# A change to a kernel

A Trainium2 kernel in raw Bass. Each change is traced through the code before it is run; then its result is given, and at the end why.

## The inputs

From the reference program:

~~~python
kernel_name = 'mk_dlrm_tower_d1_rec_r8_ab8b57'
~~~

The reference program's inputs, by name, type and shape:

~~~text
dense_ctx: float32 [1024, 16]
ids: int32 [1024, 26]
tbl_0: float32 [1000, 32]
tbl_1: float32 [12500, 32]
tbl_2: float32 [1250, 32]
tbl_3: float32 [1000, 32]
tbl_4: float32 [125000, 32]
tbl_5: float32 [12500, 32]
tbl_6: float32 [12500, 32]
tbl_7: float32 [1000, 32]
tbl_8: float32 [1000, 32]
tbl_9: float32 [1250, 32]
tbl_10: float32 [12500, 32]
tbl_11: float32 [1000, 32]
tbl_12: float32 [1000, 32]
tbl_13: float32 [1250, 32]
tbl_14: float32 [125000, 32]
tbl_15: float32 [12500, 32]
tbl_16: float32 [1250, 32]
tbl_17: float32 [1000, 32]
tbl_18: float32 [1250, 32]
tbl_19: float32 [12500, 32]
tbl_20: float32 [1250, 32]
tbl_21: float32 [125000, 32]
tbl_22: float32 [12500, 32]
tbl_23: float32 [1000, 32]
tbl_24: float32 [1250, 32]
tbl_25: float32 [125000, 32]
W_top1: float32 [272, 512]
b_top1: float32 [512]
W_top2: float32 [512, 256]
b_top2: float32 [256]
W_top3: float32 [256, 1]
L0_rec_W1: float32 [128, 26, 26]
L0_rec_b1: float32 [128]
L0_rec_W2: float32 [128, 128, 26]
L0_rec_b2: float32 [128]
~~~

## The kernel

This version passes the check below.

~~~python
import concourse.bass as bass
from concourse import mybir
from contextlib import ExitStack
F32 = mybir.dt.float32
I32 = mybir.dt.int32
ALU = mybir.AluOpType
ACT = mybir.ActivationFunctionType
BATCH, FIELDS, K, H = 1024, 26, 32, 128
DENSE, TOP1, TOP2 = 16, 512, 256
P = 128
TILES = BATCH // P
Q = P // K
R = P // Q
HALVES, RH = 2, R // 2
MID0, HIGH0 = 9, 15
LAST0 = 4
MIDS, HIGHS = HIGH0 - MID0, FIELDS - HIGH0
GROUPS = (range(HIGH0, FIELDS), range(MID0, HIGH0), range(LAST0, MID0), range(LAST0))
HOT = (0, 3, 8)
HOT0 = 3
HOT_N = (TILES - HOT0) * R
HOT_CHUNKS = 8
GATHERED = [[f for f in fs if f not in HOT] for fs in GROUPS]
assert HOT0 % 2 and all(fs == list(range(fs[0], fs[-1] + 1)) for fs in GATHERED) and len(HOT) <= HOT0
def triangle(n, first=0):
    return sum(n - a for a in range(first, n))
SMALL_PAIRS = 1 + MID0
HIGH_PAIRS = SMALL_PAIRS + triangle(MID0)
RECT = HIGH_PAIRS + triangle(FIELDS, HIGH0)
MID_PAIRS = RECT + HIGH0 * HIGHS
CORNER = MID_PAIRS + triangle(HIGH0, MID0)
US = CORNER + MID0 * MIDS
def small_at(a):
    return SMALL_PAIRS + sum(MID0 - x for x in range(a))
def mid_at(a):
    return MID_PAIRS + sum(HIGH0 - x for x in range(MID0, a))
def high_at(a):
    return HIGH_PAIRS + sum(FIELDS - x for x in range(HIGH0, a))
def rect_at(x, z):
    return RECT + x * HIGHS + z - HIGH0
def corner_at(s, m):
    return CORNER + s * MIDS + m - MID0
TRIANGLES = ([(a, small_at(a), MID0) for a in range(MID0)]
             + [(a, mid_at(a), HIGH0) for a in range(MID0, HIGH0)]
             + [(a, high_at(a), FIELDS) for a in range(HIGH0, FIELDS)])
ROW0 = (0, rect_at(MID0, HIGH0))
ROWS = (RECT, CORNER - ROW0[1])
ALL_ROWS = sum(ROWS)
COLS = (1 + FIELDS, 1 + HIGH0)
UNIT0 = (0, COLS[0])
SUM_UNITS = sum(COLS)
CROSS_UNIT = SUM_UNITS
CROSS_ROWS = MID0 * HIGHS
CORNER_S = (P - ROWS[1]) // MIDS
REST_UNIT = CROSS_UNIT + 1
REST_ROWS = (MID0 - CORNER_S) * MIDS
UNITS = REST_UNIT + 1
ONES_ROWS = ROWS[1] + CORNER_S * MIDS
SPARE = P - ROWS[1]
def first_row(m):
    return (m - MID0) * HIGHS
def packing():
    many = [m for m in range(MID0, HIGH0) if ROWS[1] - first_row(m) >= SPARE]
    packs = [(many[0], len(many), ROWS[1] - SPARE, ROWS[1], 0, 0)]
    rest = []
    for m in range(MID0, HIGH0):
        end = ROWS[1] - SPARE * (m in many)
        while end > first_row(m):
            rest.append((m, max(first_row(m), end - SPARE), end))
            end = rest[-1][1]
    used = [SPARE] * len(many) + [0] * (MID0 - len(many))
    for m, lo, hi in sorted(rest, key=lambda piece: piece[1] - piece[2]):
        host = next(x for x in range(MID0) if used[x] + hi - lo <= SPARE)
        packs.append((m, 1, lo, hi, host, used[host]))
        used[host] += hi - lo
    return packs, used
PACKS, USED = packing()
def z2_rows(unit):
    if unit < UNIT0[1]:
        return ROWS[0]
    x = unit - UNIT0[1] - 1
    return ROWS[1] + USED[x] if x < MID0 else 0
Z2_UNITS = [[u for u in range(UNIT0[c] + 1, UNIT0[c] + COLS[c]) if z2_rows(u)] for c in (0, 1)]
assert CROSS_ROWS + REST_ROWS <= P
PAIRS = FIELDS * FIELDS
BANK = 512
RPB = (4, 8)
LOOPS = TILES // 2 - 1
FILLS = [(c, r) for b in range(R // 8) for c, r in ((0, 8 * b), (0, 8 * b + 4), (1, 8 * b))]
FILLS[-3:] = FILLS[-1:] + FILLS[-3:-1]
PACKED_FILLS = len(FILLS) - 2
TURNS = -(-UNITS // 4)
assert max(ROWS) <= P and TURNS % 3 == 0 == len(FILLS) % 3
assert max(RPB[c] * COLS[c] * Q for c in (0, 1)) <= BANK and US <= BANK
def weights_of(u):
    if u == CROSS_UNIT:
        return None, RECT, CROSS_ROWS
    if u == REST_UNIT:
        return None, US - REST_ROWS, REST_ROWS
    if u == UNIT0[1]:
        return None, ROW0[1], ONES_ROWS
    c = int(u >= UNIT0[1])
    return (None if u in UNIT0 else u - UNIT0[c] - 1), ROW0[c], ROWS[c]
def dlrm_tower(nc, ids, hot_ids, table_row, tables, dense_t, w1, w2_t, vectors, wt1, wt2, out):
    with ExitStack() as ctx:
        def sb(name, shape, dt=F32):
            return ctx.enter_context(nc.sbuf_tensor(name, shape, dt))
        def sem(name):
            return ctx.enter_context(nc.semaphore(name))
        idx = [sb(f"idx{t}", [P, FIELDS], I32) for t in range(2)]
        rows = [sb(f"rows{t}", [P, FIELDS * K]) for t in range(2)]
        feats = sb("feats", [P, FIELDS, R])
        pairs = [sb(f"pairs{h}", [P, RH, ALL_ROWS]) for h in range(HALVES)]
        blocks = [sb(f"blocks{h}", [P, RH, COLS[0], Q]) for h in range(HALVES)]
        sums = sb("sums", [P, SUM_UNITS, P])
        s1 = sb("s1", [P, US])
        u_mem = sb("u_mem", [P, FIELDS, US])
        cross = sb("cross", [CROSS_ROWS + REST_ROWS, P])
        ident = sb("ident", [P, P])
        hot_idx = sb("hot_idx", [P, len(HOT), Q * HOT_N], I32)
        row_sb = sb("row_sb", [P, HOT_CHUNKS])
        hot_tables = [sb(f"hot_table{f}", [tables[f].shape[0] // HOT_CHUNKS, HOT_CHUNKS, K]) for f in HOT]
        one_hot = sb("one_hot", [P, HOT_CHUNKS, Q * HOT_N])
        hot_feats = sb("hot_feats", [P, len(HOT), HOT_N])
        vectors_sb = sb("vectors_sb", [P, 2 + TOP1 // P + 2 * (TOP2 // P)])
        b1_sb, b2_sb = vectors_sb[:, 0:1], vectors_sb[:, 1:2]
        bt1_sb = vectors_sb[:, 2:2 + TOP1 // P]
        bt2_sb = vectors_sb[:, 2 + TOP1 // P:2 + TOP1 // P + TOP2 // P]
        wt3_sb = vectors_sb[:, 2 + TOP1 // P + TOP2 // P:]
        b2k = sb("b2k", [P, 1])
        z_sb = sb("z_sb", [H, 2, P])
        h1_sb = sb("h1_sb", [P, TOP1 // P, P])
        h1_dense = sb("h1_dense", [P, TOP1 // P, BATCH])
        h2_sb = sb("h2_sb", [P, TOP2 // P, P])
        y_sb = sb("y_sb", [1, BATCH])
        wt1_z = sb("wt1_z", [H, 2, TOP1])
        wt1_d = sb("wt1_d", [P, TOP1])
        wt2_sb = sb("wt2_sb", [P, TOP1 // P, TOP2])
        dense_sb = sb("dense_sb", [P, BATCH])
        wr_mem = sb("wr_mem", [P, UNITS * H])
        w2_sb = wr_mem[:, 0:FIELDS * H].rearrange("i (j h) -> i j h", j=FIELDS)
        w1_sb = wr_mem[:, FIELDS * H:FIELDS * H + PAIRS].rearrange("i (a b) -> i a b", a=FIELDS)
        wr = wr_mem[:, :].rearrange("w (u h) -> w u h", h=H)
        banks = ctx.enter_context(nc.psum_tensor("banks", [P, 8, BANK], F32))
        feats_ps = banks[:, 0:2, :].rearrange("p b w -> p (b w)")[:, 0:FIELDS * R].rearrange(
            "p (f r) -> p f r", r=R)
        RING = (2, 3, 4)
        U_RING = (2, 3, 4, 5, 6, 7)
        z_ps = banks[:, 5, 0:2 * P].rearrange("h (l n) -> h l n", l=2)
        h1_ps = banks[:, 6, :].rearrange("h (m n) -> h m n", n=P)
        h2_ps = banks[:, 7, 0:TOP2 // P * P].rearrange("h (m n) -> h m n", n=P)
        y_ps = banks[0:1, 7, 3 * P:4 * P]
        DENSE_BANKS = (5, 6, 7)
        EARLY_DENSE = 3
        def dense_bank(n):
            return DENSE_BANKS[(n - EARLY_DENSE) % len(DENSE_BANKS)]
        HOT_BANKS = (4, 6, 6)
        DENSE_PARTS = [(m, b) for m in range(TOP1 // P) for b in range(BATCH // BANK)]
        Z1_BANK, H1_BANKS, H2_BANKS = 0, (2, 3, 4, 6), (7, 1)
        vectors_loaded = sem("vectors_loaded")
        w1_loaded = sem("w1_loaded")
        w2_loaded = [sem(f"w2_loaded{k}") for k in range(2)]
        dense_loaded = sem("dense_loaded")
        top_loaded = sem("top_loaded")
        ids_loaded = [sem(f"ids_loaded{t}") for t in range(2)]
        gathered = [[sem(f"gathered{t}_{n}") for n in range(len(GROUPS))] for t in range(2)]
        gather_started = sem("gather_started")
        ident_zeroed = sem("ident_zeroed")
        ident_made = sem("ident_made")
        s1_steps = sem("s1_steps")
        u_made = sem("u_made")
        u_kept = sem("u_kept")
        dense_zeroed = sem("dense_zeroed")
        zeroed = sem("zeroed")
        folds = sem("folds")
        hot_ids_loaded = [sem("first_hot_ids_loaded"), sem("more_hot_ids_loaded")]
        hot_tables_loaded = sem("hot_tables_loaded")
        hot_ready = sem("hot_ready")
        hot_made, hot_kept = sem("hot_made"), sem("hot_kept")
        late_gathered = [[sem(f"late_gathered{t}_{n}") for n in range(len(GROUPS))] for t in range(2)]
        feats_made = [sem(f"feats_made{n}") for n in range(len(GROUPS))]
        upper_made, all_made = feats_made[1], feats_made[-1]
        blocks_made = sem("blocks_made")
        pairs_made = sem("pairs_made")
        bank_filled = sem("bank_filled")
        bank_drained = sem("bank_drained")
        weights_moved = sem("weights_moved")
        cross_moved = sem("cross_moved")
        sums_packed = sem("sums_packed")
        dense_made, dense_kept = sem("dense_made"), sem("dense_kept")
        h1_added = sem("h1_added")
        z_made, z_kept = sem("z_made"), sem("z_kept")
        h1_made, h1_kept = sem("h1_made"), sem("h1_kept")
        h2_made, h2_kept = sem("h2_made"), sem("h2_kept")
        y_made, y_kept = sem("y_made"), sem("y_kept")
        last_z1_made, last_z1_kept = sem("last_z1_made"), sem("last_z1_kept")
        last_h1_made = sem("last_h1_made")
        last_h1_kept = [sem(f"last_h1_kept{m}") for m in range(TOP1 // P)]
        last_h2_made = sem("last_h2_made")
        last_h2_kept = [sem(f"last_h2_kept{m}") for m in range(TOP2 // P)]
        out_stored = sem("out_stored")
        LAST = (LOOPS, 1)
        def fill(g, t, k):
            return g * (2 * len(FILLS)) + (TURNS + t * len(FILLS) + k)
        def u(j, pair, *dims):
            return bass.AP(u_mem, j * US + pair, [[FIELDS * US, P], *map(list, dims)])
        block = ctx.enter_context(nc.Block())
        @block.sync
        def _(sp):
            def load_hot_ids(i):
                sp.dma_start(hot_idx[:, i, :], hot_ids[i:i + 1, :].broadcast_to([P, Q * HOT_N])).then_inc(
                    hot_ids_loaded[min(i, 1)], 16)
            sp.dma_start(idx[0][:, :], ids[0:P, :]).then_inc(ids_loaded[0], 16)
            sp.dma_start(vectors_sb[:, :], vectors).then_inc(vectors_loaded, 16)
            sp.dma_start(w1_sb.rearrange("i a b -> i (a b)"), w1).then_inc(w1_loaded, 16)
            sp.wait_ge(dense_zeroed, 2)
            sp.dma_start(wt1_d[0:DENSE, :], wt1[2 * H:2 * H + DENSE, :]).then_inc(dense_loaded, 16)
            sp.dma_start(dense_sb[0:DENSE, :], dense_t).then_inc(dense_loaded, 16)
            for k in range(2):
                if k == 1:
                    sp.dma_start(row_sb[:, :], table_row).then_inc(hot_ids_loaded[0], 16)
                    load_hot_ids(0)
                js = slice(k * FIELDS // 2, (k + 1) * FIELDS // 2)
                sp.dma_start(w2_sb[:, js, :].rearrange("i j h -> i (j h)"),
                             w2_t[:, js.start * H:js.stop * H]).then_inc(w2_loaded[k], 16)
            sp.dma_start(idx[1][:, :], ids[P:2 * P, :]).then_inc(ids_loaded[1], 16)
            sp.dma_start(wt1_z[:, :, :], wt1[0:2 * H, :].rearrange("(l h) n -> h l n", l=2)).then_inc(top_loaded, 16)
            for i in range(1, len(HOT)):
                load_hot_ids(i)
            for i, f in enumerate(HOT):
                sp.dma_start(hot_tables[i][:, :, :],
                             tables[f].rearrange("(p c) k -> p c k", c=HOT_CHUNKS)).then_inc(
                                 hot_tables_loaded, 16)
            sp.dma_start(wt2_sb[:, :, :], wt2.rearrange("(m h) n -> h m n", h=P)).then_inc(top_loaded, 16)
            def load_ids(g, t):
                sp.wait_ge(all_made, g * 2 + (t + 1))
                sp.dma_start(idx[t % 2][:, :],
                             ids[bass.ds(g * (2 * P) + (t + 2) * P, P), :]).then_inc(ids_loaded[t % 2], 16)
            def pack(units, moved):
                first = UNIT0[1] + 1
                for m, n, lo, hi, host, at in PACKS:
                    sp.dma_start(units[ROWS[1] + at:ROWS[1] + at + hi - lo, first + host:first + host + n, :],
                                 units[lo:hi, first + m:first + m + n, :]).then_inc(moved, 16)
            def move_sums(g, t):
                sp.wait_ge(bank_drained, fill(g, t, PACKED_FILLS))
                pack(sums, sums_packed)
                sp.wait_ge(bank_drained, fill(g, t + 1, 0))
                for to, ss, fs in ((sums[ROWS[1]:ONES_ROWS, UNIT0[1], :], range(CORNER_S), range(MID0, HIGH0)),
                                   (cross[0:CROSS_ROWS, :], range(MID0), range(HIGH0, FIELDS)),
                                   (cross[CROSS_ROWS:CROSS_ROWS + REST_ROWS, :], range(CORNER_S, MID0),
                                    range(MID0, HIGH0))):
                    sp.dma_start(to, sums[1 + ss.start:1 + ss.stop, 1 + fs.start:1 + fs.stop, :]).then_inc(
                        cross_moved, 16)
            sp.wait_ge(bank_drained, TURNS)
            pack(wr, weights_moved)
            sp.dma_start(wr[CROSS_ROWS:CROSS_ROWS + REST_ROWS, CROSS_UNIT, :],
                         wr[0:REST_ROWS, REST_UNIT, :]).then_inc(weights_moved, 16)
            sp.wait_ge(all_made, 1)
            sp.dma_start(idx[0][:, :], ids[2 * P:3 * P, :]).then_inc(ids_loaded[0], 16)
            move_sums(0, 0)
            load_ids(0, 1)
            move_sums(0, 1)
            with sp.Fori(1, LOOPS) as g:
                for t in range(2):
                    load_ids(g, t)
                    move_sums(g, t)
            move_sums(LOOPS, 0)
            move_sums(LOOPS, 1)
            sp.wait_ge(y_kept, TILES)
            sp.dma_start(out, y_sb[:, :]).then_inc(out_stored, 16)
            sp.wait_ge(out_stored, 16)
        @block.gpsimd
        def _(pool):
            pool.memset(dense_sb[:, :], 0.0).then_inc(dense_zeroed, 1)
            pool.memset(ident[:, :], 0.0).then_inc(ident_zeroed, 1)
            pool.wait_ge(ident_zeroed, 1)
            pool.affine_select(out=ident[:, :], in_=ident[:, :], compare_op=ALU.not_equal, fill=1.0,
                               base=0, pattern=[[-1, P]], channel_multiplier=1).then_inc(ident_made, 1)
            def gather(g, t, late=False):
                pool.wait_ge(ids_loaded[t % 2], (g + (t // 2 + 1)) * 16)
                pool.sem_inc(gather_started, 1)
                for n, fs in enumerate(GROUPS):
                    done = (late_gathered if late else gathered)[t % 2][n]
                    for f in GATHERED[n] if late else fs:
                        pool.indirect_dma_start(
                            rows[t % 2][:, f * K:(f + 1) * K], None, tables[f],
                            bass.IndirectOffsetOnAxis(ap=idx[t % 2][:, f:f + 1], axis=0),
                        ).then_inc(done, 16)
            for t in range(HOT0):
                gather(0, t)
            with pool.Fori(HOT0 // 2, LOOPS) as g:
                for t in (1, 2):
                    gather(g, t, late=True)
            gather(*LAST, late=True)
        @block.vector
        def _(dve):
            dve.memset(wt1_d[:, :], 0.0).then_inc(dense_zeroed, 1)
            dve.memset(s1[:, 1:SMALL_PAIRS], 0.0)
            dve.wait_ge(w1_loaded, 16)
            diagonal = w1_sb.rearrange("i a b -> i (a b)")[:, 0:PAIRS:FIELDS + 1]
            dve.tensor_scalar(diagonal, diagonal, 0.5, None, ALU.mult).then_inc(s1_steps, 1)
            dve.wait_ge(vectors_loaded, 16)
            dve.tensor_copy(s1[:, 0:1], b1_sb)
            dve.tensor_scalar(b2k[:, :], b2_sb, float(K), None, ALU.mult)
            w1_ba = w1_sb.rearrange("i a b -> i b a")
            def both_orders(place, a, b):
                n = (a.stop - a.start) * (b.stop - b.start)
                return dve.tensor_tensor(
                    s1[:, place:place + n].rearrange("i (a b) -> i a b", b=b.stop - b.start),
                    w1_sb[:, a, b], w1_ba[:, a, b], ALU.add)
            both_orders(CORNER, slice(0, MID0), slice(MID0, HIGH0))
            both_orders(RECT, slice(0, HIGH0), slice(HIGH0, FIELDS))
            dve.wait_ge(s1_steps, 1)
            for a, place, end in TRIANGLES:
                last = both_orders(place, slice(a, a + 1), slice(a, end))
            last.then_inc(s1_steps, 1)
            for h in range(HALVES):
                last = dve.memset(blocks[h][:, :, :, :].rearrange("p r c q -> p (r c q)"), 0.0)
            last.then_inc(zeroed, 1)
            dve.wait_ge(zeroed, 1)
            for h in range(HALVES):
                for q in range(Q):
                    dve.memset(blocks[h][q * K:(q + 1) * K, :, 0, q], 1.0)
                dve.memset(pairs[h][:, :, 0], 1.0)
            def add(to, part):
                return dve.tensor_tensor(to, to, part, ALU.add)
            def make_one_hot(i):
                if i == 0:
                    dve.wait_ge(hot_ids_loaded[0], 16 * 2)
                if i == 1:
                    dve.wait_ge(hot_ids_loaded[1], 16 * (len(HOT) - 1))
                if i:
                    dve.wait_ge(hot_made, i)
                size = tables[HOT[i]].shape[0] // HOT_CHUNKS
                for c in range(HOT_CHUNKS):
                    last = dve.tensor_scalar(one_hot[0:size, c, :], hot_idx[0:size, i, :], row_sb[0:size, c:c + 1],
                                             None, ALU.is_equal)
                last.then_inc(hot_ready, 1)
            def transpose(g, t, n, late=False):
                if late:
                    fs = slice(GATHERED[n][0], GATHERED[n][-1] + 1)
                    dve.wait_ge(late_gathered[t % 2][n], g * (16 * len(GATHERED[n])))
                else:
                    fs = slice(GROUPS[n].start, GROUPS[n].stop)
                    dve.wait_ge(gathered[t % 2][n], (g + (t // 2 + 1)) * (16 * len(GROUPS[n])))
                fk = slice(fs.start * K, fs.stop * K)
                dve.transpose(feats[:, fs, :].rearrange("p f r -> p (f r)"), rows[t % 2][:, fk])
                dve.transpose(feats_ps[:, fs, :].rearrange("p f r -> p (f r)"),
                              rows[t % 2][:, fk]).then_inc(feats_made[n], 1)
            def products(h, a, end, row):
                rs = slice(h * RH, (h + 1) * RH)
                bs = slice(HIGH0 if end == FIELDS and a < HIGH0 else a, end)
                n = bs.stop - bs.start
                return dve.tensor_tensor(
                    pairs[h][:, :, row:row + n].rearrange("p r w -> p w r"), feats_ps[:, bs, rs],
                    feats[:, a:a + 1, rs].broadcast_to([P, n, RH]), ALU.mult)
            def make_rows(h, n, columns=True):
                fs = GROUPS[n]
                if n == 1:
                    for m in fs:
                        products(h, m, FIELDS, ROWS[0] + (m - MID0) * HIGHS)
                if n >= 2:
                    rs = slice(h * RH, (h + 1) * RH)
                    for q in range(Q) if columns else ():
                        part = slice(q * K, (q + 1) * K)
                        dve.tensor_copy(blocks[h][part, :, 1 + fs.start:1 + fs.stop, q].rearrange("p r f -> p f r"),
                                        feats_ps[part, fs.start:fs.stop, rs])
                    dve.tensor_copy(pairs[h][:, :, 1 + fs.start:1 + fs.stop].rearrange("p r w -> p w r"),
                                    feats_ps[:, fs.start:fs.stop, rs])
                for a, place, end in TRIANGLES[fs.start:fs.stop]:
                    last = products(h, a, end, place if place < ROWS[0] else place - ROW0[1] + ROWS[0])
                return last
            def tile(g, t, late=False):
                dve.wait_ge(pairs_made, g * (2 * HALVES) + HALVES * t)
                dve.wait_ge(blocks_made, g * (2 * HALVES) + HALVES * t)
                if late:
                    for i, f in enumerate(HOT):
                        hot = hot_feats[:, i, bass.ds(g * (2 * R) + (t - HOT0) * R, R)]
                        dve.tensor_copy(feats[:, f, :], hot)
                        dve.tensor_copy(feats_ps[:, f, :], hot)
                def rows_of(n):
                    transpose(g, t, n, late)
                    dve.wait_ge(feats_made[n], g * 2 + (t + 1))
                def half_free(h):
                    dve.wait_ge(bank_filled, fill(g, t - 1, (h + 1) * len(FILLS) // HALVES))
                rows_of(0)
                half_free(0)
                make_rows(0, 0)
                rows_of(1)
                make_rows(0, 1)
                half_free(1)
                make_rows(1, 0)
                rows_of(2)
                make_rows(0, 2)
                rows_of(3)
                make_rows(0, 3).then_inc(pairs_made, 1)
                for n in (1, 2, 3):
                    last = make_rows(1, n)
                last.then_inc(pairs_made, 1)
            def add_dense(g, t):
                dve.wait_ge(h1_made, g * 2 + (t + 1))
                dve.tensor_tensor(h1_sb[:, :, :], h1_ps, h1_dense[:, :, bass.ds(g * (2 * P) + t * P, P)],
                                  ALU.add).then_inc(h1_added, 1)
            make_one_hot(0)
            S, M, Z = MID0, MIDS, HIGHS
            HALF_HIGH = HIGH0 + HIGHS // 2
            for a in range(MID0, HIGH0):
                dve.wait_ge(u_kept, a + 1)
                add(u(0, rect_at(a, HIGH0), (US, S), (1, Z)), u(a, rect_at(0, HIGH0), (Z, S), (1, Z)))
                last = add(u(0, mid_at(a), (US, S), (1, HIGH0 - a)), u(a, corner_at(0, a), (M, S), (1, HIGH0 - a)))
                if a > MID0:
                    add(u(MID0, rect_at(a, HIGH0), (US, a - MID0), (1, Z)),
                        u(a, rect_at(MID0, HIGH0), (Z, a - MID0), (1, Z)))
            for a in range(MID0):
                last = add(u(MID0, small_at(a), (US, M), (1, S - a)), u(a, corner_at(a, MID0), (1, M), (US, S - a)))
            last.then_inc(folds, 1)
            dve.wait_ge(folds, 1)
            for a in range(MID0, HIGH0 - 1):
                add(u(0, mid_at(a) + 1, (US, S), (1, HIGH0 - a - 1)), u(a + 1, corner_at(0, a), (M, S), (US, HIGH0 - a - 1)))
            for a in range(MID0 - 1):
                add(u(MID0, small_at(a) + 1, (US, M), (1, S - a - 1)), u(a, corner_at(a + 1, MID0), (1, M), (M, S - a - 1)))
            def first_of_small(zs):
                for a in range(MID0):
                    add(u(zs.start, small_at(a), (US, len(zs)), (1, S - a)),
                        u(a, rect_at(a, zs.start), (1, len(zs)), (US, S - a)))
            for a in range(HIGH0, FIELDS):
                dve.wait_ge(u_kept, a + 1)
                add(u(0, high_at(a), (US, HIGH0), (1, FIELDS - a)), u(a, rect_at(0, a), (Z, HIGH0), (1, FIELDS - a)))
                add(u(0, rect_at(MID0, a), (US, S), (Z, M)), u(a, corner_at(0, MID0), (M, S), (1, M)))
                if a == HALF_HIGH:
                    first_of_small(range(HIGH0, HALF_HIGH + 1))
                if a == FIELDS - 4:
                    transpose(0, 0, 0)
                if a == FIELDS - 2:
                    transpose(0, 0, 1)
            first_of_small(range(HALF_HIGH + 1, FIELDS))
            for a in range(MID0, HIGH0):
                last = add(u(a, rect_at(a, HIGH0), (Z, HIGH0 - a), (1, Z)), u(HIGH0, mid_at(a), (1, HIGH0 - a), (US, Z)))
            last.then_inc(folds, 1)
            dve.wait_ge(folds, 2)
            for a in range(HIGH0, FIELDS - 1):
                add(u(0, high_at(a) + 1, (US, HIGH0), (1, FIELDS - a - 1)), u(a + 1, rect_at(0, a), (Z, HIGH0), (US, FIELDS - a - 1)))
            for a in range(MID0 - 1):
                last = add(u(HIGH0, small_at(a) + 1, (US, Z), (1, S - a - 1)), u(a, rect_at(a + 1, HIGH0), (1, Z), (Z, S - a - 1)))
            last.then_inc(folds, 1)
            for n in range(2, len(GROUPS)):
                transpose(0, 0, n)
            for h in range(HALVES):
                for n in range(len(GROUPS)):
                    dve.wait_ge(feats_made[n], 1)
                    last = make_rows(h, n, columns=False)
                last.then_inc(pairs_made, 1)
            dve.wait_ge(dense_kept, BATCH // BANK * (TOP1 // P))
            for t in range(1, HOT0):
                if t < len(HOT):
                    make_one_hot(t)
                tile(0, t)
                add_dense(0, t - 1)
            dve.wait_ge(hot_kept, len(HOT))
            with dve.Fori(HOT0 // 2, LOOPS) as g:
                for t in (1, 2):
                    tile(g, t, late=True)
                    add_dense(g, t - 1)
            tile(*LAST, late=True)
            add_dense(LOOPS, 0)
            for m in range(1, TOP1 // P, 2):
                dve.wait_ge(last_h1_made, m + 1)
                dve.tensor_scalar(h1_sb[:, m, :], banks[:, H1_BANKS[m], 0:P], bt1_sb[:, m:m + 1], 0.0,
                                  ALU.add, ALU.max).then_inc(last_h1_kept[m], 1)
            dve.wait_ge(last_h2_made, 2)
            dve.tensor_scalar(h2_sb[:, 1, :], banks[:, H2_BANKS[1], 0:P], bt2_sb[:, 1:2], 0.0,
                              ALU.add, ALU.max).then_inc(last_h2_kept[1], 1)
        @block.tensor
        def _(pe):
            def dense_part(n):
                m, b = DENSE_PARTS[n]
                pe.matmul(banks[:, dense_bank(n), :], wt1_d[:, m * P:(m + 1) * P],
                          dense_sb[:, b * BANK:(b + 1) * BANK], start=True, stop=True).then_inc(dense_made, 1)
            pe.wait_ge(dense_loaded, 16 * 2)
            for n in range(EARLY_DENSE):
                dense_part(n)
            pe.wait_ge(s1_steps, 2)
            for j in range(FIELDS):
                if j % (FIELDS // 2) == 0:
                    pe.wait_ge(w2_loaded[j // (FIELDS // 2)], 16)
                if j >= len(U_RING):
                    pe.wait_ge(u_kept, j + 1 - len(U_RING))
                elif U_RING[j] in [dense_bank(n) for n in range(EARLY_DENSE)]:
                    pe.wait_ge(dense_kept, EARLY_DENSE)
                pe.matmul(banks[:, U_RING[j % len(U_RING)], 0:US], w2_sb[:, j, :], s1[:, :],
                          start=True, stop=True).then_inc(u_made, 1)
            def sums_fill(g, t, k):
                c, r0 = FILLS[k]
                if k % (len(FILLS) // HALVES) == 0:
                    pe.wait_ge(blocks_made, g * 4 + (2 * t + r0 // RH + 1))
                    pe.wait_ge(pairs_made, g * 4 + (2 * t + r0 // RH + 1))
                pe.wait_ge(bank_drained, fill(g, t, k - 2))
                width = COLS[c] * Q
                for r in range(r0, r0 + RPB[c]):
                    h, at_row = r // RH, c * ROWS[0]
                    last = pe.matmul(banks[0:ROWS[c], RING[k % 3], (r - r0) * width:(r - r0 + 1) * width],
                                     pairs[h][:, r % RH, at_row:at_row + ROWS[c]],
                                     blocks[h][:, r % RH, 0:COLS[c], :].rearrange("p c q -> p (c q)"),
                                     start=True, stop=True)
                last.then_inc(bank_filled, 1)
            def z2(units):
                for unit in units:
                    n = z2_rows(unit)
                    last = pe.matmul(z_ps[:, 1, :], wr[0:n, unit, :], sums[0:n, unit, :],
                                     start=(unit == Z2_UNITS[0][0]), stop=(unit == Z2_UNITS[1][-1]))
                return last
            def z1(z1_ps):
                pe.matmul(z1_ps, wr[0:ROWS[0], UNIT0[0], :], sums[0:ROWS[0], UNIT0[0], :], start=True, stop=False)
                pe.matmul(z1_ps, wr[0:ONES_ROWS, UNIT0[1], :], sums[0:ONES_ROWS, UNIT0[1], :],
                          start=False, stop=False)
                n = CROSS_ROWS + REST_ROWS
                return pe.matmul(z1_ps, wr[0:n, CROSS_UNIT, :], cross[:, :], start=False, stop=True)
            def z(g, t):
                pe.wait_ge(bank_drained, fill(g, t + 1, 0))
                z2(Z2_UNITS[0])
                pe.wait_ge(sums_packed, (g * 2 + (t + 1)) * (16 * len(PACKS)))
                z2(Z2_UNITS[1])
            def z_rest(g, t):
                pe.wait_ge(cross_moved, (g * 2 + (t + 1)) * (16 * 3))
                z1(z_ps[:, 0, :]).then_inc(z_made, 1)
            def hidden1(g, t):
                pe.wait_ge(z_kept, g * 2 + (t + 1))
                for m in range(TOP1 // P):
                    ms = slice(m * P, (m + 1) * P)
                    pe.matmul(h1_ps[:, m, :], wt1_z[:, 0, ms], z_sb[:, 0, :], start=True, stop=False)
                    last = pe.matmul(h1_ps[:, m, :], wt1_z[:, 1, ms], z_sb[:, 1, :], start=False, stop=True)
                last.then_inc(h1_made, 1)
            def hidden2(g, t):
                pe.wait_ge(h1_kept, g * 2 + (t + 1))
                for m in range(TOP2 // P):
                    for c in range(TOP1 // P):
                        last = pe.matmul(h2_ps[:, m, :], wt2_sb[:, c, m * P:(m + 1) * P], h1_sb[:, c, :],
                                         start=(c == 0), stop=(c == TOP1 // P - 1))
                last.then_inc(h2_made, 1)
            def output(g, t):
                pe.wait_ge(h2_kept, g * 2 + (t + 1))
                for c in range(TOP2 // P):
                    last = pe.matmul(y_ps, wt3_sb[:, c:c + 1], h2_sb[:, c, :],
                                     start=(c == 0), stop=(c == TOP2 // P - 1))
                last.then_inc(y_made, 1)
            def tile(g, t):
                for k in range(len(FILLS)):
                    sums_fill(g, t, k)
                    if k == 2:
                        hidden1(g, t - 1)
                hidden2(g, t - 1)
                z(g, t)
                output(g, t - 1)
                z_rest(g, t)
            def hot(i):
                pe.wait_ge(hot_tables_loaded, 16 * len(HOT))
                pe.wait_ge(hot_ready, i + 1)
                size = tables[HOT[i]].shape[0] // HOT_CHUNKS
                for c in range(HOT_CHUNKS):
                    for q in range(Q):
                        last = pe.matmul(banks[q * K:(q + 1) * K, HOT_BANKS[i], 0:HOT_N], hot_tables[i][:, c, :],
                                         one_hot[0:size, c, q * HOT_N:(q + 1) * HOT_N],
                                         start=(c == 0), stop=(c == HOT_CHUNKS - 1))
                last.then_inc(hot_made, 1)
            for n in range(EARLY_DENSE, len(DENSE_PARTS) - 1):
                if n - EARLY_DENSE >= len(DENSE_BANKS):
                    pe.wait_ge(dense_kept, n + 1 - len(DENSE_BANKS))
                else:
                    pe.wait_ge(u_kept, 1 + max(j for j in range(FIELDS)
                                               if U_RING[j % len(U_RING)] == dense_bank(n)))
                dense_part(n)
            pe.wait_ge(u_kept, FIELDS)
            hot(0)
            pe.wait_ge(ident_made, 1)
            pe.wait_ge(folds, 3)
            for k in range(TURNS):
                if RING[k % 3] == HOT_BANKS[0] and k < 3:
                    pe.wait_ge(hot_kept, 1)
                if k >= 3:
                    pe.wait_ge(bank_drained, k - 2)
                for unit in range(4 * k, min(4 * k + 4, UNITS)):
                    j, pair, n = weights_of(unit)
                    weights = s1[:, pair:pair + n] if j is None else u_mem[:, j, pair:pair + n]
                    last = pe.transpose(banks[0:n, RING[k % 3], (unit % 4) * H:(unit % 4 + 1) * H],
                                        weights, ident[:, :])
                last.then_inc(bank_filled, 1)
            for k in range(len(FILLS)):
                sums_fill(0, 0, k)
            pe.wait_ge(dense_kept, len(DENSE_PARTS) - 1)
            dense_part(len(DENSE_PARTS) - 1)
            pe.wait_ge(weights_moved, 16 * (len(PACKS) + 1))
            z(0, 0)
            z_rest(0, 0)
            pe.wait_ge(top_loaded, 16 * 2)
            for t in range(1, HOT0):
                if t < len(HOT):
                    hot(t)
                tile(0, t)
            with pe.Fori(HOT0 // 2, LOOPS) as g:
                for t in (1, 2):
                    tile(g, t)
            g, t = LAST
            for k in range(len(FILLS)):
                sums_fill(g, t, k)
                if k == 1:
                    hidden1(g, t - 1)
                elif k == 7:
                    hidden2(g, t - 1)
            output(g, t - 1)
            pe.wait_ge(bank_drained, fill(g, t + 1, 0))
            z2(Z2_UNITS[0])
            pe.wait_ge(sums_packed, TILES * (16 * len(PACKS)))
            z2(Z2_UNITS[1][:-3])
            pe.wait_ge(cross_moved, TILES * (16 * 3))
            z1(banks[:, Z1_BANK, 0:P]).then_inc(last_z1_made, 1)
            z2(Z2_UNITS[1][-3:]).then_inc(z_made, 1)
            pe.wait_ge(last_z1_kept, 1)
            for m, bank in enumerate(H1_BANKS):
                ms = slice(m * P, (m + 1) * P)
                pe.matmul(banks[:, bank, 0:P], wt1_z[:, 0, ms], z_sb[:, 0, :], start=True, stop=False)
                pe.matmul(banks[:, bank, 0:P], wt1_d[:, ms], dense_sb[:, BATCH - P:BATCH], start=False, stop=False)
            pe.wait_ge(z_kept, TILES)
            for m, bank in enumerate(H1_BANKS):
                pe.matmul(banks[:, bank, 0:P], wt1_z[:, 1, m * P:(m + 1) * P], z_sb[:, 1, :],
                          start=False, stop=True).then_inc(last_h1_made, 1)
            for c in range(TOP1 // P):
                pe.wait_ge(last_h1_kept[c], 1)
                for m, bank in enumerate(H2_BANKS):
                    last = pe.matmul(banks[:, bank, 0:P], wt2_sb[:, c, m * P:(m + 1) * P], h1_sb[:, c, :],
                                     start=(c == 0), stop=(c == TOP1 // P - 1))
                    if c == TOP1 // P - 1:
                        last.then_inc(last_h2_made, 1)
            for c in range(TOP2 // P):
                pe.wait_ge(last_h2_kept[c], 1)
                last = pe.matmul(y_ps, wt3_sb[:, c:c + 1], h2_sb[:, c, :],
                                 start=(c == 0), stop=(c == TOP2 // P - 1))
            last.then_inc(y_made, 1)
        @block.scalar
        def _(act):
            def keep_dense(n):
                m, b = DENSE_PARTS[n]
                act.wait_ge(dense_made, n + 1)
                act.activation(h1_dense[:, m, b * BANK:(b + 1) * BANK], banks[:, dense_bank(n), :],
                               ACT.Identity, bias=bt1_sb[:, m:m + 1]).then_inc(dense_kept, 1)
            act.wait_ge(vectors_loaded, 16)
            for n in range(EARLY_DENSE):
                keep_dense(n)
            for j in range(FIELDS):
                act.wait_ge(u_made, j + 1)
                act.activation(u_mem[:, j, :], banks[:, U_RING[j % len(U_RING)], 0:US], ACT.Copy).then_inc(u_kept, 1)
            def columns(h, lo, hi):
                for q in range(Q):
                    part = slice(q * K, (q + 1) * K)
                    last = act.activation(
                        blocks[h][part, :, 1 + lo:1 + hi, q].rearrange("p r f -> p f r"),
                        feats[part, lo:hi, h * RH:(h + 1) * RH], ACT.Copy)
                return last
            def make_blocks(g, t, halves=range(HALVES)):
                act.wait_ge(upper_made, g * 2 + (t + 1))
                for h in halves:
                    columns(h, MID0, FIELDS).then_inc(blocks_made, 1)
            def keep_hot(i):
                act.wait_ge(hot_made, i + 1)
                act.activation(hot_feats[:, i, :], banks[:, HOT_BANKS[i], 0:HOT_N], ACT.Copy).then_inc(hot_kept, 1)
            def drain(g, t, k):
                c, r0 = FILLS[k]
                act.wait_ge(bank_filled, fill(g, t, k + 1))
                act.activation(
                    sums[0:ROWS[c], UNIT0[c]:UNIT0[c] + COLS[c], r0 * Q:(r0 + RPB[c]) * Q].rearrange(
                        "w c (r q) -> w c r q", q=Q),
                    banks[0:ROWS[c], RING[k % 3], 0:RPB[c] * COLS[c] * Q].rearrange(
                        "w (r c q) -> w c r q", r=RPB[c], q=Q), ACT.Copy).then_inc(bank_drained, 1)
            def keep_z(g, t):
                act.wait_ge(z_made, g * 2 + (t + 1))
                act.activation(z_sb[:, 0, :], z_ps[:, 0, :], ACT.Copy)
                act.activation(z_sb[:, 1, :], z_ps[:, 1, :], ACT.Identity, bias=b2k[:, :]).then_inc(z_kept, 1)
            def keep_h1(g, t):
                act.wait_ge(h1_added, g * 2 + (t + 1))
                act.activation(h1_sb[:, :, :], h1_sb[:, :, :], ACT.Relu).then_inc(h1_kept, 1)
            def keep_h2(g, t):
                act.wait_ge(h2_made, g * 2 + (t + 1))
                for m in range(TOP2 // P):
                    last = act.activation(h2_sb[:, m, :], h2_ps[:, m, :], ACT.Relu, bias=bt2_sb[:, m:m + 1])
                last.then_inc(h2_kept, 1)
            def keep_y(g, t):
                act.wait_ge(y_made, g * 2 + (t + 1))
                act.activation(y_sb[:, bass.ds(g * (2 * P) + t * P, P)], y_ps, ACT.Copy).then_inc(y_kept, 1)
            def tile(g, t):
                keep_z(g, t - 1)
                for k in range(len(FILLS)):
                    drain(g, t, k)
                    if k == 2:
                        keep_h1(g, t - 1)
                keep_h2(g, t - 1)
                make_blocks(g, t + 1)
                keep_y(g, t - 1)
            act.wait_ge(zeroed, 1)
            for n in range(EARLY_DENSE, len(DENSE_PARTS) - 1):
                keep_dense(n)
            act.wait_ge(upper_made, 1)
            columns(0, MID0, FIELDS)
            keep_hot(0)
            for k in range(TURNS):
                act.wait_ge(bank_filled, k + 1)
                units = range(4 * k, min(4 * k + 4, UNITS))
                for n in sorted({weights_of(unit)[2] for unit in units}):
                    same = [unit for unit in units if weights_of(unit)[2] == n]
                    last = act.activation(
                        wr[0:n, same[0]:same[-1] + 1, :].rearrange("w u h -> w (u h)"),
                        banks[0:n, RING[k % 3], (same[0] % 4) * H:(same[-1] % 4 + 1) * H], ACT.Copy)
                last.then_inc(bank_drained, 1)
                if k == TURNS - 4:
                    act.wait_ge(all_made, 1)
                    columns(0, 0, MID0).then_inc(blocks_made, 1)
            columns(1, 0, FIELDS).then_inc(blocks_made, 1)
            for k in range(len(FILLS)):
                drain(0, 0, k)
            keep_dense(len(DENSE_PARTS) - 1)
            make_blocks(0, 1)
            for t in range(1, HOT0):
                if t < len(HOT):
                    keep_hot(t)
                tile(0, t)
            with act.Fori(HOT0 // 2, LOOPS) as g:
                for t in (1, 2):
                    tile(g, t)
            g, t = LAST
            keep_z(g, t - 1)
            for k in range(len(FILLS)):
                drain(g, t, k)
                if k == 4:
                    keep_h1(g, t - 1)
                elif k == 7:
                    keep_h2(g, t - 1)
            keep_y(g, t - 1)
            act.wait_ge(last_z1_made, 1)
            act.activation(z_sb[:, 0, :], banks[:, Z1_BANK, 0:P], ACT.Copy).then_inc(last_z1_kept, 1)
            act.wait_ge(z_made, TILES)
            act.activation(z_sb[:, 1, :], z_ps[:, 1, :], ACT.Identity, bias=b2k[:, :]).then_inc(z_kept, 1)
            for m in range(0, TOP1 // P, 2):
                act.wait_ge(last_h1_made, m + 1)
                act.activation(h1_sb[:, m, :], banks[:, H1_BANKS[m], 0:P], ACT.Relu,
                               bias=bt1_sb[:, m:m + 1]).then_inc(last_h1_kept[m], 1)
            act.wait_ge(last_h2_made, 1)
            act.activation(h2_sb[:, 0, :], banks[:, H2_BANKS[0], 0:P], ACT.Relu,
                           bias=bt2_sb[:, 0:1]).then_inc(last_h2_kept[0], 1)
            act.wait_ge(y_made, TILES)
            act.activation(y_sb[:, BATCH - P:BATCH], y_ps, ACT.Copy).then_inc(y_kept, 1)
def kernel(**inputs):
    import numpy as np
    import concourse.bacc as bacc
    from concourse.bass_utils import run_bass_kernel_spmd as run
    x = {name: np.asarray(a) for name, a in inputs.items()}
    ids = x["ids"].reshape(TILES, R, Q, FIELDS).transpose(0, 2, 1, 3).reshape(BATCH, FIELDS)
    hot_ids = ids.reshape(TILES, Q, R, FIELDS)[HOT0:, :, :, list(HOT)].transpose(3, 1, 0, 2).reshape(len(HOT), -1)
    table_row = np.arange(P * HOT_CHUNKS, dtype=np.float32).reshape(P, HOT_CHUNKS)
    arrays = {"ids": ids, "hot_ids": hot_ids, "table_row": table_row}
    for f in range(FIELDS):
        arrays[f"tbl_{f}"] = x[f"tbl_{f}"]
    arrays |= {
        "dense_t": x["dense_ctx"].T,
        "w1": x["L0_rec_W1"].reshape(H, PAIRS),
        "w2_t": x["L0_rec_W2"].transpose(1, 2, 0).reshape(H, FIELDS * H),
        "vectors": np.concatenate([x[name].reshape(-1) for name in (
            "L0_rec_b1", "L0_rec_b2", "b_top1", "b_top2", "W_top3")]).reshape(-1, P).T,
        "wt1": x["W_top1"],
        "wt2": x["W_top2"],
    }
    arrays = {name: np.ascontiguousarray(a) for name, a in arrays.items()}
    nc = bacc.Bacc("TRN2", target_bir_lowering=False, num_devices=1)
    aps = {n: nc.dram_tensor(f"in_{n}", a.shape, mybir.dt.from_np(a.dtype), kind="ExternalInput").ap()
           for n, a in arrays.items()}
    out = nc.dram_tensor("out_y", (1, BATCH), F32, kind="ExternalOutput").ap()
    tables = [aps.pop(f"tbl_{f}") for f in range(FIELDS)]
    dlrm_tower(nc, tables=tables, out=out, **aps)
    r = run(nc, [{f"in_{n}": a for n, a in arrays.items()}], core_ids=[0])
    return r.results[0]["out_y"].reshape(BATCH, 1)
~~~

## The check

Each version is built for the chip and then run in the instruction-level simulator with its race detector on. The run must end, and the outputs must be finite and agree with the reference within bounds. A version can fail by a data race, a semaphore race, a deadlock, NaN or inf, wrong values, a read of memory that it has not written, or a refusal by the build. The simulator fills memory that was never written with NaN and refuses most reads of bytes that still belong to an earlier tile. The race detector takes semaphore waits and drains, with what follows from them, as order. Queue order serves between TensorE's matmuls and transposes, except in the row-tile case below; on another engine it does not order a compute instruction's write after an earlier compute instruction's read, whatever the distance. It also counts as data races, when nothing orders them, two engines on one PSUM bank and 32-partition quadrant, reads included; two matmuls from different row tiles of one tiling mode into one bank and quadrant; and two Pool instructions in which different Q7 cores both read or both write the same 16 partitions, the cores being counted from each operand's start partition. A wait on an engine's compute instruction covers its earlier compute instructions. Most reads of SBUF or PSUM bytes last written under another tensor's name are refused, padding included.

## Change 1, to the kernel above

~~~diff
--- before.py
+++ after.py
@@ -450,11 +450,12 @@
                     dve.wait_ge(feats_made[n], 1)
                     last = make_rows(h, n, columns=False)
                 last.then_inc(pairs_made, 1)
-            dve.wait_ge(dense_kept, BATCH // BANK * (TOP1 // P))
             for t in range(1, HOT0):
                 if t < len(HOT):
                     make_one_hot(t)
                 tile(0, t)
+                if t == 1:
+                    dve.wait_ge(dense_kept, len(DENSE_PARTS))
                 add_dense(0, t - 1)
             dve.wait_ge(hot_kept, len(HOT))
             with dve.Fori(HOT0 // 2, LOOPS) as g:
~~~

### Trace

1. The diff has two hunks, both on the vector queue.
 - Removed before the warm-up loop: `dve.wait_ge(dense_kept, BATCH // BANK * (TOP1 // P))`.
 - Added inside the loop at `t == 1`, between `tile(0, t)` and `add_dense(0, t - 1)`: `dve.wait_ge(dense_kept, len(DENSE_PARTS))`.
 No buffer, bank, shape or index changes. The only semaphore touched is `dense_kept`.

2. Values. `BATCH // BANK * (TOP1 // P)` is 2·4 = 8. `DENSE_PARTS` has 4·2 = 8 entries. The target is the same, so only the position moves: `make_one_hot(1)` and `tile(0, 1)` now run without that wait.

3. Is `h1_dense` still complete before its first reader? `add_dense(0, 0)` reads `h1_dense[:, :, 0:128]`, written by `keep_dense` on the scalar engine. The new wait sits directly before it and reaches 8. Later trips follow in the same stream. This read is closed.

4. Could the later wait hang? The eighth increment is `keep_dense(7)`, which follows the drains of tile 0 and needs `dense_made` 8. PE issues `dense_part(7)` after the tile-0 fills and `dense_kept` 7. Neither needs anything from `tile(0, 1)`, so no cycle forms.

5. Does `tile(0, 1)` overwrite data that the scalar engine still reads? It begins with `pairs_made` ≥ 2 and `blocks_made` ≥ 2. The second `blocks_made` increment is on `columns(1, 0, FIELDS)`, so every scalar read of tile 0's `feats` is covered. Then `half_free(0)` waits for `bank_filled` ≥ 12 + 6 = 18, and `half_free(1)` for 24, covering PE's reads of `pairs` and `blocks`. With the wait gone these accesses remain ordered.

6. Does `make_one_hot(1)` overwrite a live `one_hot`? It waits for `hot_made` ≥ 1, hence for the matmuls of `hot(0)`. The SBUF buffer is safe. Its last instruction increments `hot_ready` to 2, which releases `hot(1)` on PE, so the destination of `hot(1)` needs a look.

7. Banks. `HOT_BANKS = (4, 6, 6)`, so `hot(1)` writes bank 6, columns 0 to 159 (`HOT_N` = 5·32), and its four `q` slices cover all four quadrants. `dense_bank(7)` is `DENSE_BANKS[(7 - 3) % 3]` = `DENSE_BANKS[1]` = 6. Thus `keep_dense(7)` on the scalar engine reads bank 6, columns 0 to 511, all partitions. What orders that read before `hot(1)`?

8. PE's waits between `dense_part(7)` and `hot(1)`:
 - `dense_kept` ≥ 7 comes before `dense_part(7)` and covers the scalar engine only up to `keep_dense(6)`.
 - `weights_moved` comes from DMAs issued after `bank_drained` ≥ 12.
 - `z(0, 0)` waits `bank_drained` ≥ 24, met by `drain(0, 0, 11)`, which precedes `keep_dense(7)` in scalar order.
 - `sums_packed` and `cross_moved` come from DMAs waiting on `bank_drained` at most 24.
 - `top_loaded` and `hot_tables_loaded` are plain loads.
 - `hot_ready` ≥ 2 comes from the vector engine.

9. Does the vector engine carry the order through `hot_ready`? Before the change it waited `dense_kept` ≥ 8 and only then ran `make_one_hot(1)`, so `hot_ready` = 2 implied the bank-6 read was finished. After the change its earlier waits are `u_kept`, `folds`, `gathered`, `feats_made`, `hot_ids_loaded` and `hot_made` ≥ 1; none implies `keep_dense(7)`. The scalar increment after it, `blocks_made` 3 from `make_blocks(0, 1)`, is awaited by PE only in `sums_fill(0, 1, 0)`, after `hot(1)`.

10. So a TensorE write and a ScalarE read of bank 6, in the same quadrants, have no ordering. The Trainium skill's PSUM page says such pairs raise `PSUM_COLLISION` without arbitration and asks for a semaphore guard by bank and quadrant. The DMA waits may usually leave `keep_dense(7)` time to finish, but elapsed time is not an order the detector accepts.

11. Other bank-6 users: `hot(2)` and `hidden1(0, 0)`. The latter waits `z_kept` ≥ 1, incremented after `keep_dense(7)`, and is ordered; `hot(2)` comes later still.

12. Weighing: values, hangs and `h1_dense` hold. The lost indirect order on bank 6 is the single fault, present on every schedule as a missing order, so a data race is the forecast.

Verdict before the run: it fails with a data race (chance of passing: 4 in 100).

### Result

The version failed with a data race.

~~~text
PsumBankConflict: PSUM bank conflict (core 0): PE WRITE(banks) and the earlier Activation READ(banks) both use PSUM bank 6, partitions 0-31, and nothing orders them: the earlier instruction is Activation instruction #73 and engine PE is only synchronized with Activation instructions through #72.
Prior Instruction I-2927 : ACT Activation wait:S[dense_made]>=8 out=[dt.float32@h1_dense_set+3584:[[4096, 128], [1, 512]]] in=[dt.float32@banks_set+3072:[[4096, 128], [1, 512]], dt.float32@vectors_sb_set+5:[[10, 128], [1, 1]], 1, 0] func=ActivationFunctionType.Identity  update:S[dense_kept]++1
Current Instruction I-1899 :  PE Matmult wait:S[hot_ready]>=2 out=[dt.float32@banks_set+3072:[[4096, 32], [1, 160]]] in=[dt.float32@one_hot_set:[[5120, 125], [1, 160]], dt.float32@hot_table3_set:[[256, 125], [1, 32]]] start_tensor_calc=True stop_tensor_calc=False tile_size=(128, 32) tile_position=(0, 0) 
~~~

## Trying a fix

Steps 7 to 10 found it: Activation instruction #73, I-2927, is `keep_dense(7)` reading bank 6, and I-1899 is `hot(1)`, released by `hot_ready` ≥ 2. PE itself must wait for `dense_kept` 8 before `hot(1)`; the vector wait can stay late.

~~~diff
--- before.py
+++ after.py
@@ -594,4 +594,5 @@
             z_rest(0, 0)
             pe.wait_ge(top_loaded, 16 * 2)
+            pe.wait_ge(dense_kept, len(DENSE_PARTS))
             for t in range(1, HOT0):
                 if t < len(HOT):
~~~

The wait on PE counts the increment of `keep_dense(7)` itself, so its bank-6 read ends before `hot(1)` writes. The eighth increment needs only `dense_made` 8 and the tile-0 drains, all issued earlier by PE, so no cycle forms. The remaining risk is another order that the early vector wait carried; `pairs_made`, `blocks_made` and `bank_filled` appear to cover `tile(0, 1)`, so a pass is likely. Chance of passing: 93 in 100.

The patched version passed the check.

The run confirms that the new PE wait closes the bank-6 conflict, and the check found no second fault behind it; the patched version was not run on a chip. The try is wrong to call the tile-0 drains issued by PE: they are Activation instructions, and what PE issued earlier is `dense_part(7)` and the fills that the drains wait for. No cycle forms all the same. The patch cures the fault and keeps the later vector wait. It gives up only letting PE pass into `hot(1)` before `keep_dense(7)` ends. The same wait could stand directly before `hot(t)` at `t == 1`.

## Why change 1 failed

The simulator's check decides: two engines on one bank and quadrant need an order. Before the change, PE inherited it through `hot_ready`, because the vector engine waited for the eighth `dense_kept` before `make_one_hot(1)`. Whether a chip would overlap the two is unclear: PE also waits for `cross_moved` DMAs started after the last drain of tile 0, which likely outlast the read but do not order it.

The trace in hindsight. Steps 7 to 9 decided it: both instructions on bank 6, and no PE wait that implies `keep_dense(7)`.

Step 1 is false in "The diff has two hunks": it has one, with two edits. Step 11's "Other bank-6 users: `hot(2)` and `hidden1(0, 0)`" is incomplete: `U_RING` and `H1_BANKS` also contain 6, and dense parts 1 and 4 use it. Those earlier parts are covered by `dense_kept` ≥ 7. Step 9's list of the vector engine's earlier waits is incomplete too: it leaves out `w1_loaded`, `vectors_loaded`, `s1_steps` and `zeroed`, none of which implies `keep_dense(7)` either.

The result bears out step 10: the DMA waits do not count as order. The pass of the patched version agrees with steps 4 and 5: the wait moved on the vector engine brought no hang and no other lost order that the check found.

To carry over. When a wait is moved later on one engine, list the semaphores that engine increments between the old and new places, and check what their waiters on other engines had inherited, PSUM bank reuse included.
